# A change to a kernel

A Trainium2 kernel in raw Bass. Each change is traced through the code before it is run; then its result is given, and at the end why.

## The inputs

From the reference program:

~~~python
kernel_name = 'mk_adj_resnorm_d2_adj_r2_edbdba'
_drawn_inputs = setup_inputs
def setup_inputs(seed: int=0):
    np.random.seed(seed)
    _w = jnp.asarray
    def _rec_inputs():
        import jax
        import jax.numpy as jnp
        _gk = jax.random.key(seed)
        x = -0.0005207 + 1.001 * jax.random.normal(jax.random.fold_in(_gk, 1), (8192, 128), jnp.float32)
        _a = jax.random.bernoulli(jax.random.fold_in(_gk, 2), 0.000488281, (8192, 8192))
        _a = jnp.logical_or(_a, jnp.swapaxes(_a, -1, -2))
        _a = jnp.logical_or(_a, jnp.eye(8192, dtype=bool))
        adj = _a.astype(jnp.int32)
        return (x, adj)
    x, adj = _rec_inputs()
    def _L0_gnn_setup():
        import jax, jax.numpy as jnp
        import numpy as np
        ALPHA = 0.2
        MASK_VAL = -9000000000000000.0
        key = jax.random.key(seed)
        k1, k2, k3, k4 = jax.random.split(key, 4)
        N, Fin, Fout = (4096, 128, 128)
        h = jax.random.normal(k1, (N, Fin), dtype=jnp.float32)
        adj = jax.random.randint(k2, (N, N), 0, 2, dtype=jnp.int32)
        W = jax.random.normal(k3, (Fin, Fout), dtype=jnp.float32) * 0.06
        a = jax.random.normal(k4, (2 * Fout, 1), dtype=jnp.float32) * 0.06
        return {'h': h, 'adj': adj, 'W': W, 'a': a}
    _L0_gnn_all = _L0_gnn_setup()
    _L0_gnn_in = {k: v for k, v in _L0_gnn_all.items() if k in ('W', 'a')}
    del _L0_gnn_all
    def _L1_gnn_setup():
        import jax, jax.numpy as jnp
        import numpy as np
        N = 8192
        F_IN = 128
        F_OUT = 128
        key = jax.random.key(seed)
        k1, k2, k3 = jax.random.split(key, 3)
        x = jax.random.normal(k1, (N, F_IN), dtype=jnp.float32)
        adj = jax.random.randint(k2, (N, N), 0, 2, dtype=jnp.int32)
        stdv = np.sqrt(6.0 / (2 * F_IN + F_OUT)).astype(np.float32)
        weight = jax.random.uniform(k3, (2 * F_IN, F_OUT), dtype=jnp.float32, minval=-stdv, maxval=stdv)
        bias = jnp.zeros((F_OUT,), dtype=jnp.float32)
        return {'x': x, 'adj': adj, 'weight': weight, 'bias': bias}
    _L1_gnn_all = _L1_gnn_setup()
    _L1_gnn_in = {k: v for k, v in _L1_gnn_all.items() if k in ('weight', 'bias')}
    del _L1_gnn_all
    return {'x': x, 'adj': adj, 'L0_gnn_W': _L0_gnn_in['W'], 'L0_gnn_a': _L0_gnn_in['a'], 'L1_gnn_weight': _L1_gnn_in['weight'], 'L1_gnn_bias': _L1_gnn_in['bias']}
def setup_inputs(seed=0):
    import zlib
    import numpy as np
    out = dict(_drawn_inputs(seed))
    spreads = {'L1_gnn_bias': (0.0, 0.1)}
    factors = {}
    for name, (base, spread) in spreads.items():
        noise = np.random.default_rng([zlib.crc32(name.encode()), seed]).standard_normal(out[name].shape)
        drawn = base * np.exp(spread * noise) if base else spread * noise
        out[name] = jnp.asarray(drawn.astype(out[name].dtype))
    for name, factor in factors.items():
        out[name] = (out[name] * factor).astype(out[name].dtype)
    return out
~~~

## The kernel

This version passes the check below. Parts that the changes do not touch are left out, as marked.

~~~python
from contextlib import ExitStack
import concourse.bass as bass
from concourse import mybir
ALU = mybir.AluOpType
ACT = mybir.ActivationFunctionType
AX = mybir.AxisListType
F32 = mybir.dt.float32
BF16 = mybir.dt.bfloat16
F16 = mybir.dt.float16
F8 = mybir.dt.float8e4
U16 = mybir.dt.uint16
U8 = mybir.dt.uint8
I32 = mybir.dt.int32
P = 128
BITS = 16
WPT = P // BITS
TPG = 2
GROUP = TPG * P
PAIR = 2
TILES = PAIR * TPG
ROWS = TILES * P
WPR = ROWS // BITS
UNIT = 16
HALF = 8
MASK_SLOTS = 8
EDGE_SLOTS = 4
EDGES = 0x4040
BIG = 2.0 ** 88
X_SCALE = 2.0 ** 11
# ... lines 30 to 34 left out
RING_1 = 4
EPS = 1e-5
ALPHA = 0.2
def adj_resnorm_kernel(nc, x, adj, w0, a0, w1, b1, consts, out):
    N, F = x.shape
    NG = N // GROUP
    NJ = N // P
# ... lines 42 to 48 stand in the diff
    WPU = UNIT * WPR
    NR = N // ROWS
# ... lines 51 to 57 stand in the diff
            return ctx.enter_context(nc.sbuf_tensor(name, shape, dt))
        def sem(name):
            return ctx.enter_context(nc.semaphore(name))
        words = sb("words", [P, NG, NJ * WPR // PAIR], U16)
        factors = sb("factors", [P, 2, NJ, PITCH], F16)
        adj_space = sb("adj_space", [P, N], I32)
        edge_ring = sb("edge_ring", [P, EDGE_SLOTS, UNIT, P], U16)
        level_ring = sb("level_ring", [P, MASK_SLOTS, HALF, P], U16)
# ... lines 66 to 69 left out
        one = sb("one", [P, 24], F32)
        mean_row = sb("mean_row", [P, FD], F32)
        part_sums = sb("part_sums", [P, TPG, ROW], F32)
# ... lines 73 to 79 stand in the diff
        x_sums = sb("x_sums", [P, NX], F32)
        wide_flag = sb("wide_flag", [P, 1], I32)
        top_low = sb("top_low", [P, 4], F32)
        wide_one = sb("wide_one", [P, 8], F32)
        ident = consts_sb[:, 0:P]
        s_col, t_col, t_big, e_col, f_col, u_col, v_col, y_col, uy_col, vy_col, e_den, f_den = \
            (cols[:, k, :] for k in range(12))
# ... lines 87 to 93 stand in the diff
        exp_in = part_sums[:, :, 0:F]
        wh = words[:, NG // 2:, :].rearrange("p g w -> p (g w)").bitcast(F32)[:, 0:NJ * F]\
            .rearrange("p (j f) -> p j f", f=F)
        early = words[:, 2:NG // 2, :].rearrange("p g w -> p (g w)").bitcast(F32)
        sizes, at, early_of = dict(product=3 * UNIT * F, wq=F + 2, w_turn=P, a_sb=2,
# ... lines 99 to 105 left out
        x_t = product[:, 2, 0:2 * XB, :].rearrange("p (k j) f -> p k (j f)", k=2)
        wq, w_turn, a_sb, s_turn, sum_xb = (early_of[n] for n in ("wq", "w_turn", "a_sb", "s_turn", "sum_xb"))
# ... lines 108 to 120 stand in the diff
        consts_in, w0_in, a0_in, w1_in, bias_in = (sem(n) for n in "consts_in w0_in a0_in w1_in bias_in".split())
# ... lines 122 to 131 stand in the diff
        mean_made, mean_ok, one_row_ok = (sem(n) for n in "mean_made mean_ok one_row_ok".split())
        t_top_ok, t_max_ok, wh_one_ok, wh_max_ok = (sem(n) for n in "t_top_ok t_max_ok wh_one_ok wh_max_ok".split())
        neg_ok, y_ok_col, uy_ok, exp_cols_ok, t_big_ok = (sem(n) for n in "neg_ok y_col_ok uy_ok exp_cols_ok t_big_ok".split())
        guard_ok, inv_ok, scale_ok, den_ok, den_hi_ok = (sem(n) for n in "guard_ok inv_ok scale_ok den_ok den_hi_ok".split())
        ef_ok, product_ok, high_ok, e_low_ok, f_low_ok = (
            sem(n) for n in "ef_ok product_ok high_ok e_low_ok f_low_ok".split())
# ... lines 138 to 163 stand in the diff
        s_rows = s_dram[0:NJ, :].rearrange("(g j) p -> g (j p)", g=NG)
        t_row_dram = s_dram[NJ:2 * NJ, :].rearrange("j p -> (j p)")
# ... lines 166 to 183 left out
        def _(sp):
# ... lines 185 to 226 left out
            for k in range(NJ // HALF):
                sp.wait_ge(mask_used, 8 * (NG - 1) + k + 1 + MASK_SLOTS)
                if k == NJ // HALF - 2:
                    load_x(NG - 1)
                    store_x1(NG - 2)
# ... lines 232 to 238 stand in the diff
                sp.wait_ge(w_max, i + 1)
                sp.dma_start(adj_all, adj_rows[i]).then_inc(w_adj_in, 16)
                sp.wait_ge(w_y, i + 1)
                sp.dma_start(rows_x[:, 0, :], x_tile[i]).then_inc(w_x_in, 16)
            with sp.If(wide > 0):
                for k in range(NJ // HALF):
                    sp.wait_ge(parts_in[k], 16)
# ... lines 246 to 248 left out
                sp.sem_inc(w_stored, 32)
                sp.dma_start(t_all, t_row_dram.partition_broadcast(P)).then_inc(w_t_in, 16)
                sp.dma_start(wh_all, wh_dram.rearrange("(j p) f -> p j f", p=P)).then_inc(w_wh_in, 16)
                with sp.Fori(0, NJ) as i:
                    wide_loads(i)
                    sp.wait_ge(w_x1, i + 1)
                    sp.dma_start(x1_tile[i], rows_y[:, 0, :]).then_inc(w_stored, 16)
# ... lines 256 to 276 stand in the diff
            def load_adj(n, c, first=False):
                if not first:
                    pool.wait_ge(packed, UPG * (n - 1) + c + 1)
                    pool.sem_inc(adj_free, 1)
                pool.dma_start(adj_ring[:, c, :, :], adj_tiles[n, :, :, c * COLS:(c + 1) * COLS]).then_inc(adj_in[c], 16)
            pool.memset(minus_half, -0.5).then_inc(half_ok, 1)
# ... lines 283 to 296 left out
            def loads(n, cs):
# ... lines 298 to 315 left out
        def _(act):
# ... lines 317 to 339 left out
            def scores(g, slot, h, first=False):
                if not (first and h < MASK_SLOTS):
                    act.wait_ge(mask_used, 8 * g + h + 1)
                    act.sem_inc(slot_free, 1)
                for j in range(HALF):
                    a = act.activation(level_bytes[:, h % MASK_SLOTS, j, :], s_row[:, slot, :], ACT.Relu,
# ... lines 346 to 366 stand in the diff
                act.wait_ge(s_row_in[slot], 16 * loads)
                for h in range(8):
                    scores(g, slot, h)
                    if second and h == UPG + 1:
# ... lines 371 to 378 stand in the diff
                        copy_words(*next_words[h // 2])
                    if h == 6:
                        exponential(g - 1)
            for c in range(UPG):
# ... lines 383 to 395 left out
                if c == 0:
                    act.wait_ge(uy_ok, 2)
                    act.activation(u_col, uy_col, ACT.Exp).then_inc(exp_cols_ok, 1)
                    act.activation(v_col, vy_col, ACT.Exp).then_inc(exp_cols_ok, 1)
# ... lines 400 to 402 left out
            with act.Fori(2, NR - 1) as n:
                group(PAIR * n, 0, n + 1, {1: (n, 3), 3: (n + 1, 0)})
                group(PAIR * n + 1, 1, n + 1, {1: (n + 1, 1), 3: (n + 1, 2)})
# ... lines 406 to 412 stand in the diff
                with act.Fori(0, NJ) as i:
# ... lines 414 to 417 left out
                    for q in range(NX):
                        act.wait_ge(w_turned, NX * i + q + 1)
                        act.wait_ge(w_sum, NX * i + q + 1)
                        act.activation(prob_t[q % 2], turn_ps[q % 2][:, :], ACT.Copy).then_inc(w_copied, 1)
                    act.wait_ge(w_elu_in, i + 1)
# ... lines 423 to 447 stand in the diff
            pe.sem_inc(mask1_used, RING_1)
            pe.wait_ge(consts_in, 16)
            pe.wait_ge(w0_in, 16)
            pe.transpose(turn_ps[0][:, 0:P], wq[:, 0:F], ident).then_inc(w0_turned, 1)
# ... lines 452 to 500 left out
            def multiply(g, h, factors_in=False, first=False, pack_chunk=None):
                pe.wait_ge(mask_ok, 8 * g + h + 1)
                pe.sem_inc(masks_there, 1)
                for a in range(2 * TPG):
                    b, neg = a // 2, a % 2
# ... lines 506 to 518 stand in the diff
                        if a == 2 * TPG - 1 and j == HALF - 1:
                            m.then_inc(mask_used, 1)
                        if pack_chunk is not None and j % 2:
# ... lines 522 to 524 left out
            def group(g, packs):
                for c in range(UPG):
                    for h in (2 * c, 2 * c + 1):
                        n, pack_chunk = packs.get(c, (0, None)) if h % 2 else (0, None)
                        if pack_chunk is not None:
# ... lines 530 to 535 stand in the diff
                for h in (2 * c, 2 * c + 1):
# ... lines 537 to 545 left out
            with pe.If(is_wide(pe) > 0):
# ... lines 547 to 556 left out
                with pe.Fori(0, NJ) as i:
                    pe.wait_ge(w_exp, 2 * i + 2)
                    pe.wait_ge(w_hidden, i + 1)
                    for q in range(NX):
                        wide_turn(i, q)
                        pe.wait_ge(w_copied, NX * i + q + 3)
                        for j in range(XB):
                            m = pe.matmul(acc[0][:, 0:F], prob_t[q % 2][:, j * P:(j + 1) * P], wh_all[:, XB * q + j, :],
                                          start=(q == 0 and j == 0), stop=(q == NX - 1 and j == XB - 1))
# ... lines 566 to 629 stand in the diff
                weight = 2.0 ** (TILES * (a + 2 * e)) / F8_ONE
                if i:
                    dve.wait_ge(pack_w_ok, i)
                    dve.scalar_tensor_tensor(out=pack_w[:, 0, :], in0=digit, scalar=weight, in1=pack_w[:, 0, :],
                                             op0=ALU.mult, op1=ALU.add).then_inc(pack_w_ok, 1)
# ... lines 635 to 696 left out
            def unpack(n, q, c, ring, slot):
                src = row_words[:, n, c * WPU:(c + 1) * WPU].rearrange("p (j w) -> p j w", j=UNIT)
                for b in range(TPG):
                    for a in range(2):
                        k = TILES * a + TPG * q + b
                        at = b * (P // 2) + a * WPR
                        to = ring[:, slot, :, at:at + WPR]
                        if k < 7:
                            d = dve.tensor_scalar(to, src, 6 - k, EDGES, ALU.logical_shift_left, ALU.bitwise_and)
                        else:
                            d = dve.tensor_scalar(to, src, k - 6, EDGES, ALU.logical_shift_right, ALU.bitwise_and)
                return d
# ... lines 709 to 719 left out
            dve.tensor_scalar(y_col, s_col, t_max, None, ALU.add).then_inc(y_ok_col, 1)
# ... lines 721 to 726 stand in the diff
            dve.wait_ge(den_hi_ok, 2)
            for k, den in enumerate((e_den, f_den)):
                dve.tensor_tensor(factors[:, k, :, ROW - 1], den, factors[:, k, :, F], ALU.subtract)\
# ... lines 730 to 762 left out
            def low_of(n, done):
                c, k = n // 2, n % 2
                js = slice(c * UNIT, (c + 1) * UNIT)
                dve.wait_ge(high_ok, n + 1)
                dve.tensor_tensor(factors[:, k, js, FD:FD + F], product[:, n % 3, :, :], factors[:, k, js, 0:F],
# ... lines 768 to 783 stand in the diff
                dve.tensor_tensor(nd, nd, row_sums[:, :, FD:ROW], ALU.add).then_inc(nd_ok, 1)
            def fill_empty(g):
                dve.wait_ge(flag_ok, g + 1)
# ... lines 787 to 797 left out
            def elu_and_residual(g, first=False):
                dve.wait_ge(exp_ok, g + 1)
                dve.scalar_tensor_tensor(out=hidden, in0=hidden, scalar=0.0, in1=exp_in, op0=ALU.max, op1=ALU.add)\
                    .then_inc(elu_ok, 1)
                dve.wait_ge(elu_ok, g + 1)
                dve.wait_ge(rows_in, 16 * (g + 1))
                if not first:
# ... lines 805 to 815 stand in the diff
                dve.tensor_scalar(flag, row_sums[:, :, F], 0.0, None, ALU.is_equal).then_inc(flag_ok, 1)
# ... lines 817 to 842 stand in the diff
                if 1 in joins:
# ... lines 844 to 869 left out
            with dve.Fori(2, NR - 1) as n:
                group(n, 0, {0: (n + 1, 0), 3: (n + 1, 1)})
# ... lines 872 to 911 stand in the diff
            fill_empty(NG - 1)
# ... lines 913 to 919 stand in the diff
                STEPS = 18
# ... lines 921 to 952 left out
                dve.bn_stats(stats[:, 0, :], rows_y[:, 0, :]).then_inc(w_stats, 1)
                dve.wait_ge(ones_ok, 1)
                dve.wait_ge(w_stats, i + 1)
                dve.bn_aggr(mv[:, 0, :], stats[:, 0, :]).then_inc(w_mv, TPG)
                dve.wait_ge(w_rstd, TPG * (i + 1))
                dve.tensor_scalar(rows_y[:, 0, :], rows_y[:, 0, :], mv[:, 0, 0:1], rstd[:, 0:1],
# ... lines 959 to 965 stand in the diff
                dve.wait_ge(w_t_in, 16)
                dve.sem_inc(w_hidden, 1)
# ... lines 968 to 990 stand in the diff
    from concourse import mybir as _mybir
# ... lines 992 to 1007 left out
~~~

## The check

Each version is built for the chip and then run in the instruction-level simulator with its race detector on. The run must end, and the outputs must be finite and agree with the reference within bounds. A version can fail by a data race, a semaphore race, a deadlock, NaN or inf, wrong values, a read of memory that it has not written, or a refusal by the build. The simulator fills memory that was never written with NaN and refuses most reads of bytes that still belong to an earlier tile. The race detector takes semaphore waits and drains, with what follows from them, as order. Queue order serves between TensorE's matmuls and transposes, except in the row-tile case below; on another engine it does not order a compute instruction's write after an earlier compute instruction's read, whatever the distance. It also counts as data races, when nothing orders them, two engines on one PSUM bank and 32-partition quadrant, reads included; two matmuls from different row tiles of one tiling mode into one bank and quadrant; and two Pool instructions in which different Q7 cores both read or both write the same 16 partitions, the cores being counted from each operand's start partition. A wait on an engine's compute instruction covers its earlier compute instructions. Most reads of SBUF or PSUM bytes last written under another tensor's name are refused, padding included.

## Change 1, to the kernel above

~~~diff
--- before.py
+++ after.py
@@ -42,7 +42,9 @@
     UPG = NJ // UNIT
     FD = F + 1
     ROW = 2 * FD
-    PITCH = ROW + (-ROW) % 8
+    WIDE_ROW = ROW + 1
+    PITCH = WIDE_ROW + (-WIDE_ROW) % 8
+    PARTS = 2 * F
     XB = 4
     NX = NJ // XB
     COLS = UNIT * P
@@ -51,7 +53,7 @@
     s_dram = nc.dram_tensor("s_and_t", [2 * NJ, P], F32, kind="Internal").ap()
     wh_dram = nc.dram_tensor("wh_rows", [N, F], F32, kind="Internal").ap()
     x1_dram = nc.dram_tensor("x1_rows", [N, F], F32, kind="Internal").ap()
-    parts_dram = nc.dram_tensor("x1_parts", [N, ROW], F16, kind="Internal").ap()
+    parts_dram = nc.dram_tensor("x1_parts", [N, PARTS], F16, kind="Internal").ap()
     ctx = ExitStack()
     with ctx:
         def sb(name, shape, dt):
@@ -73,7 +75,7 @@
         row_sums = sb("row_sums", [P, TPG, ROW], F32)
         rows_x = sb("rows_x", [P, TPG, F], F32)
         rows_y = sb("rows_y", [P, TPG, F], F32)
-        parts = sb("parts", [P, TPG, ROW], F16)
+        parts = sb("parts", [P, TPG, PARTS], F16)
         stats = sb("stats", [P, TPG, 6], F32)
         mv = sb("mv", [P, TPG, 2], F32)
         wh_top = sb("wh_top", [P, NX], F32)
@@ -87,7 +89,8 @@
         t_max, _, wh_max, wh_one, neg_t, neg_ft, inv_wh, scale_e, ones, sum_x = (one[:, k:k + 1] for k in range(10))
         t_max, t_spread = top_low[:, 2:3], wide_one[:, 7:8]
         half_max, row_max, neg_max, half_sum, row_sum = (wide_one[:, a:b] for a, b in ((0, 2), (2, 3), (3, 4), (4, 6), (6, 7)))
-        minus_half, inv_den, flag, var_eps, rstd, minus_mean, shift = (one[:, k:k + 2] for k in range(10, 24, 2))
+        minus_half, inv_den, flag, var_eps, rstd, pos_edges = (one[:, k:k + 2] for k in range(10, 22, 2))
+        degree, inv_degree = y_col, uy_col
         nd = row_sums[:, :, 0:FD]
         hidden = row_sums[:, :, 0:F]
         scaled = row_sums[:, :, FD:FD + F]
@@ -108,13 +111,15 @@
         adj_ring = adj_space[:, :].bitcast(U8).rearrange("p (s t c) -> p s t c", s=ADJ_SLOTS, t=TILES)
         joined = adj_space[:, :].rearrange("p (s t c) -> p s t c", s=ADJ_SLOTS, t=TILES)
         row_words = words[:, :, :].rearrange("p (n q) w -> p n (q w)", q=PAIR)
-        ring_1 = adj_space[:, :].bitcast(U16)[:, 0:RING_1 * UNIT * P]\
-            .rearrange("p (s j r) -> p s j r", s=RING_1, j=UNIT)
+        ring_1 = adj_space[:, :].bitcast(U16).rearrange("p (s j r) -> p s j r", s=RING_1, j=UNIT)
         ring_1_bytes = ring_1.bitcast(F8)
         late = edge_ring[:, 0, :, :].rearrange("p j r -> p (j r)").bitcast(F32)
         w1_sb = late[:, 0:2 * F].rearrange("p (k o) -> p k o", k=2)
         bias_row = late[:, 2 * F:3 * F]
-        turned = level_ring[:, 0, :, :].rearrange("p j r -> p (j r)").bitcast(F32)[:, 0:2 * TPG * P]
+        last = level_ring[:, :, :, :].rearrange("p s j r -> p (s j r)").bitcast(F32)
+        x1_turned, sums_turned = (last[:, k * TILES * P:(k + 1) * TILES * P] for k in range(2))
+        x1_in, y_ring = (last[:, k * 2 * TILES * F:(k + 1) * 2 * TILES * F].rearrange("p (s b f) -> p s b f", s=2, b=TILES)
+                         for k in (1, 2))
         acc = [ctx.enter_context(nc.psum_tensor(f"acc{k}", [P, 512], F32)) for k in range(2 * TPG)]
         pack_ps = [ctx.enter_context(nc.psum_tensor(f"pack_ps{k}", [P, 512], F32)) for k in range(2)]
         turn_ps = [ctx.enter_context(nc.psum_tensor(f"turn_ps{k}", [P, 512], F32)) for k in range(2)]
@@ -122,10 +127,10 @@
         x_in_sem = [sem(f"x_in{k}") for k in range(NX // 2)]
         adj_in = [sem(f"adj_in{c}") for c in range(ADJ_SLOTS)]
         s_row_in = [sem("s_row_in0"), sem("s_row_in1")]
-        rows_in, rows1_in = sem("rows_in"), sem("rows1_in")
+        rows_in, rows1_in = sem("rows_in"), [sem("rows1_in0"), sem("rows1_in1")]
         parts_in = [sem(f"parts_in{k}") for k in range(NJ // HALF)]
         s_out, x1_out, parts_out, y_out = (sem(n) for n in "s_out x1_out parts_out y_out".split())
-        pack_w_ok, ones_ok, half_ok, tail_ok = (sem(n) for n in "pack_w_ok ones_ok half_ok tail_ok".split())
+        pack_w_ok, ones_ok, half_ok = (sem(n) for n in "pack_w_ok ones_ok half_ok".split())
         w0_turned, w_turn_ok, wa_made, wa_ok = (sem(n) for n in "w0_turned w_turn_ok wa_made wa_ok".split())
         x_turned, x_t_ok, wh_made, wh_ok, top_ok = (sem(n) for n in "x_turned x_t_ok wh_made wh_ok top_ok".split())
         s_turned, s_turn_ok, sum_x_ok, sum_xb_ok = (sem(n) for n in "s_turned s_turn_ok sum_x_ok sum_xb_ok".split())
@@ -138,26 +143,27 @@
         joined_tiles, joined_ok, packed, words_ok, unpacked = (sem(n) for n in "joined_tiles joined_ok packed words_ok unpacked".split())
         score_ok, mask_ok, mask_used, acc_done, neg_ready = (sem(n) for n in "score_ok mask_ok mask_used acc_done neg_ready".split())
         slot_free, masks_there, sums_read, adj_free = (sem(n) for n in "slot_free masks_there sums_read adj_free".split())
-        pos_copied, neg_added, nd_ok, flag_ok, full_ok, inv_den_ok, hidden_ok, exp_in_ok, exp_ok, elu_ok = (
-            sem(n) for n in "pos_copied neg_added nd_ok flag_ok full_ok inv_den_ok hidden_ok exp_in_ok exp_ok elu_ok".split())
-        y_ok, stats_ok, mv_ok, var_ok, rstd_ok, minus_ok, shift_ok, x1_ok, high_part, low_part = (
-            sem(n) for n in "y_ok stats_ok mv_ok var_ok rstd_ok minus_ok shift_ok x1_ok high_part low_part".split())
-        fill_ok, relu_ok, scaled_ok = sem("fill_ok"), sem("relu_ok"), sem("scaled_ok")
+        pos_scaled, neg_added, nd_ok, flag_ok, full_ok, inv_den_ok, hidden_ok, exp_in_ok, exp_ok, elu_ok = (
+            sem(n) for n in "pos_scaled neg_added nd_ok flag_ok full_ok inv_den_ok hidden_ok exp_in_ok exp_ok elu_ok".split())
+        y_ok, stats_ok, mv_ok, var_ok, rstd_ok, x1_ok, high_part, low_part = (
+            sem(n) for n in "y_ok stats_ok mv_ok var_ok rstd_ok x1_ok high_part low_part".split())
         (low_ok, spread_ok, wide_ok, wh_saved, wh_out, w_t_in, w_wh_in, w_adj_in, w_x_in, w_stored, w_parts_in, w_step,
          w_max, w_exp, w_turned, w_copied, w_sum, w_hidden, w_elu_in, w_elu, w_y, w_stats, w_mv, w_var, w_rstd, w_x1, w_high,
          w_low, w_masks) = (sem(n) for n in (
             "low_ok spread_ok wide_ok wh_saved wh_out w_t_in w_wh_in w_adj_in w_x_in w_stored w_parts_in w_step "
             "w_max w_exp w_turned w_copied w_sum w_hidden w_elu_in w_elu w_y w_stats w_mv w_var w_rstd w_x1 w_high "
             "w_low w_masks").split())
-        mask1_ok, mask1_used, acc1_done, copied1, nd1_ok, inv1_ok, mean1_ok, turned1, turned1_ok, proj1_ok, xb1_ok = (
-            sem(n) for n in ("mask1_ok mask1_used acc1_done copied1 nd1_ok inv1_ok mean1_ok turned1 turned1_ok "
-                             "proj1_ok xb1_ok").split())
+        mask1_ok, mask1_used, sum_copied, inv1_ok, turned1, turned1_ok, proj_x_ok, proj1_ok, biased, xb1_ok = (
+            sem(n) for n in ("mask1_ok mask1_used sum_copied inv1_ok turned1 turned1_ok proj_x_ok "
+                             "proj1_ok biased xb1_ok").split())
+        edge_col_ok, degree_ok = sem("edge_col_ok"), sem("degree_ok")
         y1_ok, stats1_ok, mv1_ok, var1_ok, rstd1_ok, out_ok = (
             sem(n) for n in "y1_ok stats1_ok mv1_ok var1_ok rstd1_ok out_ok".split())
         x_tiles = x.rearrange("(j p) f -> p j f", p=P)
         adj_tiles = adj.rearrange("(n t p) c -> n p t c", n=NR, t=TILES)
         out_rows = out.rearrange("(g b p) f -> g p b f", g=NG, p=P)
         x_rows = x.rearrange("(g b p) f -> g p b f", g=NG, p=P)
+        x1_blocks = x1_dram.rearrange("(n b p) f -> n p b f", n=NR, p=P)
         x1_rows = x1_dram.rearrange("(g b p) f -> g p b f", g=NG, p=P)
         parts_rows = parts_dram.rearrange("(g b p) f -> g p b f", g=NG, p=P)
         parts_tiles = parts_dram.rearrange("(j p) f -> p j f", p=P)
@@ -232,7 +238,7 @@
                 if k == NJ // HALF - 1:
                     store_x1(NG - 1)
                 sp.wait_ge(parts_out, 16 * GPH * (k + 1))
-                sp.dma_start(factors[:, 0, HALF * k:HALF * (k + 1), 0:ROW], parts_tiles[:, HALF * k:HALF * (k + 1), :])\
+                sp.dma_start(factors[:, 0, HALF * k:HALF * (k + 1), 0:PARTS], parts_tiles[:, HALF * k:HALF * (k + 1), :])\
                     .then_inc(parts_in[k], 16)
             sp.wait_ge(x1_out, 16 * NG)
             def wide_loads(i):
@@ -256,21 +262,26 @@
                     sp.wait_ge(w_low, i + 1)
                     sp.dma_start(parts_tile[i], parts[:, 0, :]).then_inc(w_stored, 16)
                 sp.wait_ge(w_stored, 32 * (NJ + 1))
-                sp.dma_start(factors[:, 0, :, 0:ROW], parts_tiles).then_inc(w_parts_in, 16)
-            def rows_1(g):
-                sp.dma_start(rows_x[:, :, :], x1_rows[g]).then_inc(rows1_in, 16)
-            def store_1(g):
-                sp.wait_ge(out_ok, TPG * (g + 1))
-                sp.dma_start(out_rows[g], rows_y[:, :, :]).then_inc(y_out, 16)
-            rows_1(0)
+                sp.dma_start(factors[:, 0, :, 0:PARTS], parts_tiles).then_inc(w_parts_in, 16)
+            def rows_1(n, slot, first=False):
+                if not first:
+                    sp.wait_ge(turned1, n - 1)
+                    sp.wait_ge(biased, n - 1)
+                sp.dma_start(x1_in[:, slot, :, :], x1_blocks[n]).then_inc(rows1_in[slot], 16)
+            def store_1(n, slot):
+                for q in range(PAIR):
+                    sp.wait_ge(out_ok, TPG * (PAIR * n + q + 1))
+                    sp.dma_start(out_rows[PAIR * n + q], y_ring[:, slot, TPG * q:TPG * (q + 1), :]).then_inc(y_out, 16)
+            rows_1(0, 0, True)
+            rows_1(1, 1, True)
             sp.dma_start(w1_sb, w1.rearrange("(k f) o -> f k o", k=2)).then_inc(w1_in, 16)
             sp.dma_start(bias_row, b1.partition_broadcast(P)).then_inc(bias_in, 16)
-            with sp.Fori(1, NG) as g:
-                sp.wait_ge(turned1, g)
-                sp.wait_ge(xb1_ok, g)
-                rows_1(g)
-                store_1(g - 1)
-            store_1(NG - 1)
+            with sp.Fori(1, NR // 2) as m:
+                for slot in range(2):
+                    rows_1(2 * m + slot, slot)
+                    store_1(2 * m + slot - 2, slot)
+            store_1(NR - 2, 0)
+            store_1(NR - 1, 1)
             sp.wait_ge(y_out, 16 * NG)
         @block.gpsimd
         def _(pool):
@@ -346,21 +357,12 @@
                                        bias=t_big[:, h * HALF + j:h * HALF + j + 1], scale=-BIG,
                                        saturate=False)
                 a.then_inc(score_ok, 1)
-            def copy_positive(g, first=False):
-                if not first:
-                    act.wait_ge(elu_ok, g)
-                for b in range(TPG):
-                    act.wait_ge(acc_done, 3 * g + 2 * b + 1)
-                    act.activation(part_sums[:, b, :], acc[2 * b][:, 0:ROW], ACT.Copy,
-                                   scale=u_col[:, bass.ds(TPG * g + b, 1)]).then_inc(pos_copied, 1)
             def exponential(g):
                 act.wait_ge(exp_in_ok, g + 1)
                 act.activation(exp_in, exp_in, ACT.Exp).then_inc(exp_ok, 1)
             def high_parts(g, first=False):
                 act.wait_ge(x1_ok, TPG * (g + 1))
-                if first:
-                    act.wait_ge(tail_ok, 2)
-                else:
+                if not first:
                     act.wait_ge(parts_out, 16 * g)
                 act.activation(parts[:, :, 0:F], rows_y[:, :, :], ACT.Copy, scale=X_SCALE).then_inc(high_part, 1)
             def group(g, slot, loads, next_words, before_last=None, second=False):
@@ -371,8 +373,6 @@
                         act.wait_ge(wh_saved, 1)
                         act.wait_ge(e_low_ok, UPG)
                         act.wait_ge(f_low_ok, UPG)
-                    if h == 2:
-                        copy_positive(g - 1, second)
                     if h == UPG and not second:
                         high_parts(g - 2, before_last)
                     if h % 2 and h // 2 in next_words:
@@ -406,7 +406,6 @@
             group(NG - 2, 0, NR, {1: (NR - 1, 3)})
             group(NG - 1, 1, NR, {})
             high_parts(NG - 2)
-            copy_positive(NG - 1)
             exponential(NG - 1)
             high_parts(NG - 1)
             with act.If(is_wide(act) > 0):
@@ -423,25 +422,25 @@
                     act.activation(mean_row[:, 0:F], mean_row[:, 0:F], ACT.Exp).then_inc(w_elu, 1)
                     act.wait_ge(w_x1, i + 1)
                     act.activation(parts[:, 0, 0:F], rows_y[:, 0, :], ACT.Copy, scale=X_SCALE).then_inc(w_high, 1)
-            def copy_sums(g, first=False):
-                if first:
-                    act.wait_ge(elu_ok, NG)
-                else:
-                    act.wait_ge(nd1_ok, g)
-                act.wait_ge(acc1_done, g + 1)
-                act.activation(part_sums[:, 0, :], acc[0][:, 0:ROW], ACT.Copy).then_inc(copied1, 1)
-                act.wait_ge(mask1_used, UPG * (g + 1) + RING_1)
-                act.activation(part_sums[:, 1, :], acc[1][:, 0:ROW], ACT.Copy).then_inc(copied1, 1)
-            def copy_turned_1(g, first=False):
-                act.wait_ge(turned1, g + 1)
+            def copy_turned_1(n, first=False):
+                act.wait_ge(turned1, n + 1)
                 if not first:
-                    act.wait_ge(proj1_ok, g)
-                act.activation(turned, turn_ps[0][:, :], ACT.Copy).then_inc(turned1_ok, 1)
-            copy_sums(0, True)
-            copy_turned_1(0, True)
-            with act.Fori(1, NG) as g:
-                copy_sums(g)
-                copy_turned_1(g)
+                    act.wait_ge(proj_x_ok, n)
+                act.activation(x1_turned, turn_ps[0][:, :], ACT.Copy).then_inc(turned1_ok, 1)
+            def copy_sums(n, slot, first=False):
+                act.wait_ge(mask1_used, UPG * (n + 1) + RING_1)
+                if not first:
+                    act.wait_ge(proj1_ok, PAIR * n)
+                for q in range(PAIR):
+                    cs = slice(q * GROUP, (q + 1) * GROUP)
+                    act.activation(sums_turned[:, cs], pack_ps[slot][:, cs], ACT.Copy).then_inc(sum_copied, 1)
+            for n in range(2):
+                copy_turned_1(n, n == 0)
+                copy_sums(n, n, n == 0)
+            with act.Fori(1, NR // 2) as m:
+                for slot in range(2):
+                    copy_turned_1(2 * m + slot)
+                    copy_sums(2 * m + slot, slot)
         @block.tensor
         def _(pe):
             pe.sem_inc(mask_used, MASK_SLOTS)
@@ -506,13 +505,13 @@
                     if factors_in and a < 2:
                         pe.wait_ge((e_low_ok, f_low_ok)[neg], h // 2 + 1)
                     if h == 0 and not first:
-                        pe.wait_ge(neg_added if neg else pos_copied, TPG * (g - 1) + b + 1)
+                        pe.wait_ge(neg_added if neg else pos_scaled, TPG * (g - 1) + b + 1)
                         pe.sem_inc(sums_read, 1)
                     for j in range(HALF):
                         jj = h * HALF + j
                         mask = level_bytes[:, h % MASK_SLOTS, j, b * P:(b + 1) * P] if neg else \
                             edge_bytes[:, (h // 2) % EDGE_SLOTS, (h % 2) * HALF + j, b * P:(b + 1) * P]
-                        m = pe.matmul(acc[a][:, 0:ROW], mask, factors[:, neg, jj, 0:ROW],
+                        m = pe.matmul(acc[a][:, 0:WIDE_ROW], mask, factors[:, neg, jj, 0:WIDE_ROW],
                                       start=(jj == 0), stop=(jj == NJ - 1))
                         if h == 7 and a < 2 * TPG - 1 and j == HALF - 1:
                             m.then_inc(acc_done, 1)
@@ -530,6 +529,7 @@
                             packable(n, pack_chunk)
                         multiply(g, h, pack_chunk=pack_chunk)
             pe.wait_ge(den_hi_ok, 4)
+            pe.wait_ge(edge_col_ok, 1)
             for c in range(UPG):
                 if c < UPG - 1:
                     pack_bits(c + 1)
@@ -566,64 +566,69 @@
                         m.then_inc(w_sum, 1)
                 pe.wait_ge(w_parts_in, 16)
                 pe.wait_ge(w_masks, UPG)
-            def multiply_1(g, c, first=False):
-                pe.wait_ge(mask1_ok, UPG * g + c + 1)
+            def multiply_1(n, slot, c, first=False):
+                if c == 0 and not first:
+                    pe.wait_ge(sum_copied, PAIR * (n - 1))
+                    pe.sem_inc(sums_read, 1)
+                pe.wait_ge(mask1_ok, UPG * n + c + 1)
                 pe.sem_inc(masks_there, 1)
-                for b in range(TPG):
-                    if c == 0 and first:
-                        pe.wait_ge(neg_added if b else pos_copied, TPG * (NG - 1) + 1)
-                    elif c == 0:
-                        pe.wait_ge(copied1, TPG * (g - 1) + b + 1)
-                        pe.sem_inc(sums_read, 1)
-                    for j in range(UNIT):
-                        jj = c * UNIT + j
-                        if first and b == 0 and j % HALF == 0:
-                            pe.wait_ge(parts_in[jj // HALF], 16)
-                        m = pe.matmul(acc[b][:, 0:ROW], ring_1_bytes[:, c, j, b * P:(b + 1) * P], factors[:, 0, jj, 0:ROW],
-                                      start=(jj == 0), stop=(jj == NJ - 1))
-                    if c == UPG - 1 and b == 0:
-                        m.then_inc(acc1_done, 1)
+                for j in range(UNIT):
+                    jj = c * UNIT + j
+                    if first and j % HALF == 0 and slot == 0:
+                        pe.wait_ge(parts_in[jj // HALF], 16)
+                    for part in range(2):
+                        m = pe.matmul(pack_ps[slot][:, :], factors[:, 0, jj, part * F:(part + 1) * F],
+                                      ring_1_bytes[:, c, j, :], start=(jj == 0 and part == 0),
+                                      stop=(jj == NJ - 1 and part == 1))
                 m.then_inc(mask1_used, 1)
-            def turn_rows(g, first=False):
-                pe.wait_ge(mean1_ok, TPG * (g + 1))
-                pe.wait_ge(rows1_in, 16 * (g + 1))
+            def turn_rows(n, slot, loads, first=False):
+                pe.wait_ge(rows1_in[slot], 16 * loads)
                 if not first:
-                    pe.wait_ge(turned1_ok, g)
-                for k, rows in enumerate((hidden, rows_x)):
-                    for b in range(TPG):
-                        m = pe.transpose(turn_ps[0][:, (TPG * k + b) * P:(TPG * k + b + 1) * P], rows[:, b, :], ident)
+                    pe.wait_ge(turned1_ok, n)
+                for b in range(TILES):
+                    m = pe.transpose(turn_ps[0][:, b * P:(b + 1) * P], x1_in[:, slot, b, :], ident)
                 m.then_inc(turned1, 1)
-            def project(g, first=False):
-                pe.wait_ge(turned1_ok, g + 1)
+            def project_x(n, first=False):
+                pe.wait_ge(turned1_ok, n + 1)
                 if first:
                     pe.wait_ge(w1_in, 16)
                 else:
-                    pe.wait_ge(y1_ok, g)
-                for b in range(TPG):
-                    for k in range(2):
-                        m = pe.matmul(turn_ps[1][:, b * F:(b + 1) * F],
-                                      turned[:, (TPG * k + b) * P:(TPG * k + b + 1) * P], w1_sb[:, k, :],
-                                      start=(k == 0), stop=(k == 1))
-                m.then_inc(proj1_ok, 1)
-            def group_1(g, first=False, second=False):
+                    pe.wait_ge(xb1_ok, n)
+                for b in range(TILES):
+                    m = pe.matmul(turn_ps[1][:, b * F:(b + 1) * F], x1_turned[:, b * P:(b + 1) * P], w1_sb[:, 1, :],
+                                  start=True, stop=True)
+                m.then_inc(proj_x_ok, 1)
+            def project_sums(n, first=False):
+                if first:
+                    pe.wait_ge(neg_added, TPG * NG)
+                else:
+                    pe.wait_ge(y1_ok, PAIR * n)
+                for q in range(PAIR):
+                    pe.wait_ge(sum_copied, PAIR * n + q + 1)
+                    for b in range(TPG * q, TPG * (q + 1)):
+                        m = pe.matmul(acc[0][:, b * F:(b + 1) * F], sums_turned[:, b * P:(b + 1) * P], w1_sb[:, 0, :],
+                                      start=True, stop=True)
+                    m.then_inc(proj1_ok, 1)
+            def block_1(n, slot, loads, first=False, second=False):
                 for c in range(UPG):
-                    multiply_1(g, c, first)
+                    multiply_1(n, slot, c, first or second)
                     if c == 0 and not first:
-                        turn_rows(g - 1, second)
-                    if c == 1 and not first:
-                        project(g - 1, second)
-            group_1(0, first=True)
-            group_1(1, second=True)
-            with pe.Fori(2, NG) as g:
-                group_1(g)
-            turn_rows(NG - 1)
-            project(NG - 1)
+                        project_sums(n - 1, second)
+                    if c == 1:
+                        turn_rows(n, slot, loads, first)
+                    if c == 2:
+                        project_x(n, first)
+            pe.wait_ge(words_ok, UPG * NR)
+            block_1(0, 0, 1, first=True)
+            block_1(1, 1, 1, second=True)
+            with pe.Fori(1, NR // 2) as m:
+                for slot in range(2):
+                    block_1(2 * m + slot, slot, m + 1)
+            project_sums(NR - 1)
         @block.vector
         def _(dve):
             dve.memset(ones, 1.0).then_inc(ones_ok, 1)
             dve.memset(mean_row[:, F:FD], 1.0).then_inc(one_row_ok, 1)
-            dve.memset(parts[:, :, F:FD], 1.0).then_inc(tail_ok, 1)
-            dve.memset(parts[:, :, ROW - 1:ROW], 0.0).then_inc(tail_ok, 1)
             dve.wait_ge(consts_in, 16)
             for i, (a, e) in enumerate(((0, 0), (0, 1), (1, 0), (1, 1))):
                 digit = ident.rearrange("p (a w e) -> p a w e", a=2, e=2)[:, a, :, e]
@@ -721,6 +726,7 @@
             dve.wait_ge(den_ok, 2)
             for k, den in enumerate((e_den, f_den)):
                 dve.tensor_copy(factors[:, k, :, F], den).then_inc(den_hi_ok, 1)
+            dve.memset(factors[:, :, :, ROW:WIDE_ROW], 1.0).then_inc(edge_col_ok, 1)
             dve.wait_ge(y_ok_col, 1)
             dve.tensor_scalar(uy_col, y_col, 1.0 - ALPHA, 0.0, ALU.mult, ALU.min).then_inc(uy_ok, 1)
             dve.tensor_scalar(vy_col, y_col, ALPHA - 1.0, 0.0, ALU.mult, ALU.min).then_inc(uy_ok, 1)
@@ -768,16 +774,25 @@
                                   ALU.subtract)\
                     .then_inc(done, 1)
             def add_negative(g, first=False):
-                if not first:
+                if first:
+                    dve.wait_ge(exp_cols_ok, 4)
+                else:
                     dve.wait_ge(y_ok, g)
                 for b in range(TPG):
-                    dve.wait_ge(pos_copied, TPG * g + b + 1)
+                    tile = bass.ds(TPG * g + b, 1)
+                    dve.wait_ge(acc_done, 3 * g + 2 * b + 1)
+                    dve.tensor_copy(pos_edges[:, b:b + 1], acc[2 * b][:, ROW:WIDE_ROW])
+                    dve.tensor_scalar(part_sums[:, b, :], acc[2 * b][:, 0:ROW], u_col[:, tile], None, ALU.mult)\
+                        .then_inc(pos_scaled, 1)
                     if b == 0:
                         dve.wait_ge(acc_done, 3 * g + 2)
                     else:
                         dve.wait_ge(mask_used, 8 * (g + 1) + MASK_SLOTS)
+                    dve.wait_ge(pos_scaled, TPG * g + b + 1)
+                    dve.tensor_tensor(degree[:, tile], acc[2 * b + 1][:, ROW:WIDE_ROW], pos_edges[:, b:b + 1], ALU.add)\
+                        .then_inc(degree_ok, 1)
                     dve.scalar_tensor_tensor(out=row_sums[:, b, :], in0=acc[2 * b + 1][:, 0:ROW],
-                                             scalar=v_col[:, bass.ds(TPG * g + b, 1)], in1=part_sums[:, b, :],
+                                             scalar=v_col[:, tile], in1=part_sums[:, b, :],
                                              op0=ALU.mult, op1=ALU.add).then_inc(neg_added, 1)
             def add_low_sums(g):
                 dve.wait_ge(neg_added, TPG * (g + 1))
@@ -805,11 +820,11 @@
                     dve.wait_ge(x1_out, 16 * g)
                 dve.scalar_tensor_tensor(out=rows_y[:, :, :], in0=hidden, scalar=-1.0, in1=rows_x[:, :, :],
                                          op0=ALU.add, op1=ALU.add).then_inc(y_ok, 1)
-                statistics(g, stats_ok)
+                statistics(g, rows_y, y_ok, stats_ok)
                 aggregate(g, stats_ok, mv_ok)
             def low_parts(g):
                 dve.wait_ge(high_part, g + 1)
-                dve.scalar_tensor_tensor(out=parts[:, :, FD:FD + F], in0=rows_y[:, :, :], scalar=X_SCALE,
+                dve.scalar_tensor_tensor(out=parts[:, :, F:PARTS], in0=rows_y[:, :, :], scalar=X_SCALE,
                                          in1=parts[:, :, 0:F], op0=ALU.mult, op1=ALU.subtract).then_inc(low_part, 1)
             def find_empty(g):
                 dve.wait_ge(nd_ok, g + 1)
@@ -817,26 +832,26 @@
             def invert_sum(g):
                 dve.wait_ge(full_ok, g + 1)
                 dve.reciprocal(inv_den, row_sums[:, :, F]).then_inc(inv_den_ok, 1)
-            def statistics(g, stats_sem, rows_ok=None):
-                dve.wait_ge(y_ok if rows_ok is None else rows_ok, g + 1)
+            def statistics(g, rows, rows_ok, stats_sem):
+                dve.wait_ge(rows_ok, g + 1)
                 for b in range(TPG):
-                    d = dve.bn_stats(stats[:, b, :], rows_y[:, b, :])
+                    d = dve.bn_stats(stats[:, b, :], rows[:, b, :])
                 d.then_inc(stats_sem, 1)
             def aggregate(g, stats_sem, mv_sem):
                 dve.wait_ge(ones_ok, 1)
                 dve.wait_ge(stats_sem, g + 1)
                 for b in range(TPG):
                     dve.bn_aggr(mv[:, b, :], stats[:, b, :]).then_inc(mv_sem, 1)
-            def normalise(g, rstd_sem, done):
+            def normalise(g, rows, rstd_sem, done):
                 dve.wait_ge(rstd_sem, TPG * (g + 1))
                 for b in range(TPG):
-                    dve.tensor_scalar(rows_y[:, b, :], rows_y[:, b, :], mv[:, b, 0:1], rstd[:, b:b + 1],
+                    dve.tensor_scalar(rows[:, b, :], rows[:, b, :], mv[:, b, 0:1], rstd[:, b:b + 1],
                                       ALU.subtract, ALU.mult).then_inc(done, 1)
             def group(n, q, joins, second=False, third=False):
                 g = PAIR * n + q
                 masks(n, q, 0)
                 if not second:
-                    normalise(g - 2, rstd_ok, x1_ok)
+                    normalise(g - 2, rows_y, rstd_ok, x1_ok)
                 if 0 in joins:
                     join(*joins[0])
                 masks(n, q, 1, "sums", second)
@@ -872,40 +887,52 @@
                 group(n, 1, {0: (n + 1, 2), 3: (n + 1, 3)})
             group(NR - 1, 0, {})
             group(NR - 1, 1, {})
-            normalise(NG - 2, rstd_ok, x1_ok)
+            normalise(NG - 2, rows_y, rstd_ok, x1_ok)
             low_parts(NG - 2)
-            def masks_1(n, q, c):
-                dve.wait_ge(mask1_used, UPG * (PAIR * n + q) + c + 1)
-                unpack(n, q, c, ring_1, c).then_inc(mask1_ok, 1)
-            def means_1(g, first=False):
-                dve.wait_ge(copied1, TPG * (g + 1))
-                if not first:
-                    dve.wait_ge(turned1, g)
-                dve.tensor_tensor(nd, part_sums[:, :, 0:FD], part_sums[:, :, FD:ROW], ALU.add).then_inc(nd1_ok, 1)
-                dve.wait_ge(nd1_ok, g + 1)
-                dve.reciprocal(inv_den, row_sums[:, :, F]).then_inc(inv1_ok, 1)
-                dve.wait_ge(inv1_ok, g + 1)
-                for b in range(TPG):
-                    dve.tensor_scalar(hidden[:, b, :], hidden[:, b, :], inv_den[:, b:b + 1], 1.0 / X_SCALE,
-                                      ALU.mult, ALU.mult).then_inc(mean1_ok, 1)
-            def add_bias(g, first=False):
-                dve.wait_ge(rows1_in, 16 * (g + 1))
+            def unpack_1(n, c):
+                src = row_words[:, n, c * WPU:(c + 1) * WPU].rearrange("p (j w) -> p j w", j=UNIT)
+                for t in range(TILES):
+                    for a in range(2):
+                        k = TILES * a + t
+                        at = t * (P // 2) + a * WPR
+                        to = ring_1[:, c, :, at:at + WPR]
+                        if k < 7:
+                            d = dve.tensor_scalar(to, src, 6 - k, EDGES, ALU.logical_shift_left, ALU.bitwise_and)
+                        else:
+                            d = dve.tensor_scalar(to, src, k - 6, EDGES, ALU.logical_shift_right, ALU.bitwise_and)
+                return d
+            def masks_1(n, c):
+                dve.wait_ge(mask1_used, UPG * n + c + 1)
+                unpack_1(n, c).then_inc(mask1_ok, 1)
+            def add_x(n, slot, loads, first=False, second=False):
+                dve.wait_ge(rows1_in[slot], 16 * loads)
                 if first:
                     dve.wait_ge(bias_in, 16)
-                else:
-                    dve.wait_ge(y_out, 16 * g)
-                dve.tensor_tensor(rows_y[:, :, :], rows_x[:, :, :], bias_row[:, :].unsqueeze(1).to_broadcast([P, TPG, F]),
-                                  ALU.add).then_inc(xb1_ok, 1)
-            def output_1(g):
-                dve.wait_ge(xb1_ok, g + 1)
+                elif not second:
+                    dve.wait_ge(y_out, 16 * PAIR * (n - 1))
+                y = y_ring[:, slot, :, :]
+                dve.tensor_tensor(y, x1_in[:, slot, :, :], bias_row.unsqueeze(1).to_broadcast([P, TILES, F]),
+                                  ALU.add).then_inc(biased, 1)
+                dve.wait_ge(biased, n + 1)
+                dve.wait_ge(proj_x_ok, n + 1)
+                dve.tensor_tensor(y, turn_ps[1][:, :].rearrange("p (b f) -> p b f", b=TILES), y, ALU.add)\
+                    .then_inc(xb1_ok, 1)
+            def output_1(n, q, slot):
+                g = PAIR * n + q
+                rows = y_ring[:, slot, TPG * q:TPG * (q + 1), :]
+                dve.wait_ge(xb1_ok, n + 1)
                 dve.wait_ge(proj1_ok, g + 1)
-                dve.tensor_tensor(rows_y[:, :, :], turn_ps[1][:, 0:TPG * F].rearrange("p (b f) -> p b f", b=TPG),
-                                  rows_y[:, :, :], ALU.add).then_inc(y1_ok, 1)
-                statistics(g, stats1_ok, y1_ok)
+                for b in range(TPG):
+                    d = dve.scalar_tensor_tensor(out=rows[:, b, :], in0=acc[0][:, (TPG * q + b) * F:(TPG * q + b + 1) * F],
+                                                 scalar=inv_degree[:, bass.ds(TPG * g + b, 1)], in1=rows[:, b, :],
+                                                 op0=ALU.mult, op1=ALU.add)
+                d.then_inc(y1_ok, 1)
+                statistics(g, rows, y1_ok, stats1_ok)
                 aggregate(g, stats1_ok, mv1_ok)
-                normalise(g, rstd1_ok, out_ok)
+            def normalise_1(n, q, slot):
+                normalise(PAIR * n + q, y_ring[:, slot, TPG * q:TPG * (q + 1), :], rstd1_ok, out_ok)
             for c in range(UPG):
-                masks_1(0, 0, c)
+                masks_1(0, c)
             add_negative(NG - 1)
             add_low_sums(NG - 1)
             find_empty(NG - 1)
@@ -913,7 +940,7 @@
             invert_sum(NG - 1)
             divide(NG - 1)
             elu_and_residual(NG - 1)
-            normalise(NG - 1, rstd_ok, x1_ok)
+            normalise(NG - 1, rows_y, rstd_ok, x1_ok)
             low_parts(NG - 1)
             def wide_tile(i):
                 steps = [0]
@@ -959,7 +986,7 @@
                                   ALU.subtract, ALU.mult).then_inc(w_x1, 1)
                 dve.wait_ge(w_x1, i + 1)
                 dve.wait_ge(w_high, i + 1)
-                dve.scalar_tensor_tensor(out=parts[:, 0, FD:FD + F], in0=rows_y[:, 0, :], scalar=X_SCALE,
+                dve.scalar_tensor_tensor(out=parts[:, 0, F:PARTS], in0=rows_y[:, 0, :], scalar=X_SCALE,
                                          in1=parts[:, 0, 0:F], op0=ALU.mult, op1=ALU.subtract).then_inc(w_low, 1)
                 assert steps[0] == STEPS
             with dve.If(is_wide(dve) > 0):
@@ -968,23 +995,32 @@
                 with dve.Fori(0, NJ) as i:
                     wide_tile(i)
                 for c in range(UPG):
-                    unpack(0, 0, c, ring_1, c).then_inc(w_masks, 1)
-            dve.wait_ge(x1_out, 16 * NG)
-            def group_1(n, q, first=False):
-                g = PAIR * n + q
+                    unpack_1(0, c).then_inc(w_masks, 1)
+            dve.wait_ge(degree_ok, TPG * NG)
+            dve.reciprocal(inv_degree, degree).then_inc(inv1_ok, 1)
+            dve.wait_ge(inv1_ok, 1)
+            dve.tensor_scalar(inv_degree, inv_degree, 1.0 / X_SCALE, None, ALU.mult).then_inc(inv1_ok, 1)
+            dve.wait_ge(inv1_ok, 2)
+            def block_1(n, slot, loads, first=False, second=False):
                 for c in range(UPG):
-                    if c == UPG // 2:
-                        means_1(g - 1, first)
-                        add_bias(g - 1, first)
-                    masks_1(n, q, c)
-                output_1(g - 1)
-            group_1(0, 1, first=True)
-            with dve.Fori(1, NR) as n:
-                group_1(n, 0)
-                group_1(n, 1)
-            means_1(NG - 1)
-            add_bias(NG - 1)
-            output_1(NG - 1)
+                    masks_1(n, c)
+                    if c == 2:
+                        add_x(n - 1, 1 - slot, loads, first, second)
+                output_1(n - 1, 0, 1 - slot)
+                normalise_1(n - 1, 0, 1 - slot)
+                output_1(n - 1, 1, 1 - slot)
+                normalise_1(n - 1, 1, 1 - slot)
+            block_1(1, 1, 1, first=True)
+            block_1(2, 0, 1, second=True)
+            block_1(3, 1, 2)
+            with dve.Fori(2, NR // 2) as m:
+                block_1(2 * m, 0, m)
+                block_1(2 * m + 1, 1, m + 1)
+            add_x(NR - 1, 1, NR // 2)
+            output_1(NR - 1, 0, 1)
+            normalise_1(NR - 1, 0, 1)
+            output_1(NR - 1, 1, 1)
+            normalise_1(NR - 1, 1, 1)
 def kernel(x, adj, L0_gnn_W, L0_gnn_a, L1_gnn_weight, L1_gnn_bias):
     import numpy as _np
     import concourse.bacc as _bacc
~~~

### Trace

**Step 1. Hunks in order.**
- Constants: WIDE_ROW=259, PITCH stays 264, PARTS=256. parts_dram and parts lose their ones and zero columns.
- Views: pos_edges is one[:, 20:22]; degree is y_col and inv_degree is uy_col. ring_1 takes all of adj_space. level_ring is viewed as x1_turned, sums_turned, x1_in and y_ring.
- Semaphores: rows1_in is split by slot. sum_copied, proj_x_ok, biased, edge_col_ok, degree_ok and pos_scaled are new.
- SP: 512-row blocks in two slots, with stores from y_ring on y_out.
- ACT: copy_positive is gone; copy_turned_1 and copy_sums are per block.
- PE: WIDE_ROW columns in layer 0. Layer 1 sums go transposed into pack_ps[slot], x projections into turn_ps[1], sum projections into acc[0].
- DVE: a memset of the count column, positive scaling and degree in add_negative, unpack_1, add_x, output_1 and normalise_1.

**Step 2. Shapes.**
N=8192, NJ=64, NG=32, NR=16, UPG=4. adj_space holds 16384 U16, and 4 slots × 16 × 256 fills it exactly. In unpack_1, `at = t * (P // 2) + a * WPR` runs 0, 32, ... 224 with WPR=32, so 256 words give 512 mask bytes. level_ring is 8·8·128 U16 = 4096 F32. The views end at 512, 1024, 2048 and 3072, so they fit and do not overlap. The pack_ps output is 128 × 512 fp32, one full bank.

**Step 3. Is the degree on the same scale as the sums?**
Both layers' edge masks come from EDGES 0x4040. The count column is multiplied by 1.0 and x parts by X_SCALE. The mask value cancels in the ratio, and `1.0 / X_SCALE` removes the rest. The lines making the positive and negative masks are left out; u and v scaling already needs them disjoint. The identity in adj keeps the degree nonzero.

**Step 4. Are y_col and uy_col free when degree and inv_degree are written?**
Group 0 waits `exp_cols_ok, 4`. The ACT instructions behind it wait `uy_ok, 2`, whose DVE producers read y_col. That orders the first degree write after those reads. inv_degree is written only after all of layer 0. The other two exp_cols_ok increments are left out.

**Step 5. Do moved accumulator reads stay ordered?**
For g, tile b=0 waits acc_done 3g+1 before acc[0], then 3g+2 before acc[1]. Tile b=1 waits 3g+3, then mask_used 8(g+1)+8. PE's next group waits pos_scaled 2g+b+1 or neg_added of the same index. The unincremented tensor_copy precedes the incrementing tensor_scalar and is covered by it. PE already needed add_negative at h=0 through neg_added, so the new wait adds no cycle visible here. part_sums is rewritten after `y_ok, g`, which follows the elu read. pos_edges reuse is covered by that wait too.

**Step 6. Is reused level_ring memory free?**
SP waits `x1_out, 16 * NG` before rows_1(0). The last x1 depends on add_negative(31), which waited for all mask_used, so PE has left level_ring. ACT writes x1_turned after turned1, which follows rows1_in. ring_1 writes depend on the final words having been unpacked, after their packing; the waits inside masks are left out. PE also waits `words_ok, UPG * NR` = 64 before taking pack_ps.

**Step 7. Slots and load counts.**
Load n waits turned1 and biased at n-1, which cover block n-2 in that slot. PE uses loads m+1 for n=2m+slot. DVE gives add_x(0,0,1), (1,1,1), (2,0,2), (3,1,2), (4,0,3), and finally (15,1,8). All agree. pack_ps[slot] in block n waits sum_copied 2(n-1), covering block n-2. Before sums_turned is overwritten, ACT waits proj1_ok 2n.

**Step 8. Can PE and DVE meet in acc[0]?**
project_sums(n) runs q=0: it waits sum_copied 2n+1, writes acc[0][:, 0:256] and increments proj1_ok to 2n+1. For q=1 it waits only `pe.wait_ge(sum_copied, PAIR * n + q + 1)` and writes acc[0][:, 256:512].
output_1(n, 0) waits xb1_ok n+1 and `dve.wait_ge(proj1_ok, g + 1)`, with g+1 = 2n+1, then reads acc[0][:, 0:256].
Take n=0. PE waits neg_added 64 and sum_copied 1, writes columns 0–255 and makes proj1_ok 1. DVE may then read them. PE waits sum_copied 2, raised by ACT, and writes columns 256–511. ACT's second copy waits on nothing from output_1. All 512 fp32 columns are one 2 KiB bank, and both accesses cover all quadrants. Under the Trainium skill's "PSUM — Partial Sum Buffer", a TensorE write and a VectorE read collide there even on disjoint columns.

**Step 9. Does another wait order the pair?**
Before output_1(0, 0), DVE has done masks_1(1, 3), which waits mask1_used 8. The initial 4 plus block 0's 4 units satisfy that. project_sums(0) comes after multiply_1(1, 0), whose increment makes 9, so that wait does not cover it. xb1_ok reaches 1 through proj_x_ok 1, raised in block 0, before these matmuls. The y1_ok wait stands only before q=0 of the next block. In a middle case, n=7, proj1_ok 15 releases the read while PE needs only sum_copied 16. The final project_sums(15) has the same gap. The pair is unordered in every block.

**Step 10. Stores on y_out.**
add_x(2) waits y_out 32, meant for block 0's two stores. DVE has already raised out_ok to 8 through normalise_1(1, 1), so SP may have issued block 1's stores. Nothing made SP wait for block 0's completion: rows_1(3) waits turned1 and biased at 2, and add_x(1) skips y_out. One block 0 increment plus one from block 1 can therefore reach 32. "DMA: Bandwidth & Descriptors" says issue order on a queue does not give completion order. This is a semaphore race as well, met two blocks later.

**Step 11. Remaining places.**
project_x waits `xb1_ok, n` before rewriting turn_ps[1], and DVE reads that bank only after all four matmuls. turn_ps[0] waits turned1_ok. ACT's half reads of pack_ps begin after mask1_used marks the whole block finished. These close.

**Step 12. Weighing.**
Two faults stand. The acc[0] pair is unordered from block 0 and in every later block. The shared y_out count first becomes ambiguous at add_x(2). The forecast is a data race report on the acc[0] bank, between the q=1 projection matmuls and the DVE read of the q=0 half.

Verdict before the run: it fails with a data race (chance of passing: 5 in 100).

### Result

The version failed with a data race.

~~~text
PsumBankConflict: PSUM bank conflict (core 0): DVE READ(acc0) and the earlier PE WRITE(acc0) both use PSUM bank 0, partitions 0-31, and nothing orders them: the earlier instruction is PE instruction #9712 and engine DVE is only synchronized with PE instructions through #9710.
Prior Instruction I-4976 :  PE Matmult out=[dt.float32@acc0_set+384:[[512, 128], [1, 128]]] in=[dt.float32@edge_ring_set:[[4096, 128], [1, 128]], dt.float32@level_ring_set+896:[[4096, 128], [1, 128]]] start_tensor_calc=True stop_tensor_calc=True tile_size=(128, 128) tile_position=(0, 0)  update:S[proj1_ok]++1
Current Instruction I-7081 : DVE TensorScalarPtr wait:S[proj1_ok]>=1 out=[dt.float32@level_ring_set+2048:[[4096, 128], [1, 128]]] in=[dt.float32@acc0_set:[[512, 128], [1, 128]], dt.float32@cols_set+512:[[768, 128], [1, 1]], dt.float32@level_ring_set+2048:[[4096, 128], [1, 128]]] op0=AluOpType.mult reverse0=False op1=AluOpType.add reverse1=False apply_transpose=False is_tensor_scalar_addr=False is_scalar_tensor_tensor=True is_tensor_tensor_scan=False negate_second_output=False 
~~~

## Trying a fix

Steps 8 and 9 found it: PE #9712, the `acc0_set+384` projection, is unordered with DVE I-7081, released by `proj1_ok` 1. Each q needs its own bank, which keeps the early release. Step 10's `y_out` ambiguity needs one count per slot.

~~~diff
--- before.py
+++ after.py
@@ -130,5 +130,6 @@
         rows_in, rows1_in = sem("rows_in"), [sem("rows1_in0"), sem("rows1_in1")]
         parts_in = [sem(f"parts_in{k}") for k in range(NJ // HALF)]
-        s_out, x1_out, parts_out, y_out = (sem(n) for n in "s_out x1_out parts_out y_out".split())
+        s_out, x1_out, parts_out = (sem(n) for n in "s_out x1_out parts_out".split())
+        y_out = [sem("y_out0"), sem("y_out1")]
         pack_w_ok, ones_ok, half_ok = (sem(n) for n in "pack_w_ok ones_ok half_ok".split())
         w0_turned, w_turn_ok, wa_made, wa_ok = (sem(n) for n in "w0_turned w_turn_ok wa_made wa_ok".split())
@@ -272,5 +273,5 @@
                 for q in range(PAIR):
                     sp.wait_ge(out_ok, TPG * (PAIR * n + q + 1))
-                    sp.dma_start(out_rows[PAIR * n + q], y_ring[:, slot, TPG * q:TPG * (q + 1), :]).then_inc(y_out, 16)
+                    sp.dma_start(out_rows[PAIR * n + q], y_ring[:, slot, TPG * q:TPG * (q + 1), :]).then_inc(y_out[slot], 16)
             rows_1(0, 0, True)
             rows_1(1, 1, True)
@@ -283,5 +284,6 @@
             store_1(NR - 2, 0)
             store_1(NR - 1, 1)
-            sp.wait_ge(y_out, 16 * NG)
+            for slot in range(2):
+                sp.wait_ge(y_out[slot], 16 * NR)
         @block.gpsimd
         def _(pool):
@@ -607,5 +609,5 @@
                     pe.wait_ge(sum_copied, PAIR * n + q + 1)
                     for b in range(TPG * q, TPG * (q + 1)):
-                        m = pe.matmul(acc[0][:, b * F:(b + 1) * F], sums_turned[:, b * P:(b + 1) * P], w1_sb[:, 0, :],
+                        m = pe.matmul(acc[q][:, b * F:(b + 1) * F], sums_turned[:, b * P:(b + 1) * P], w1_sb[:, 0, :],
                                       start=True, stop=True)
                     m.then_inc(proj1_ok, 1)
@@ -910,5 +912,5 @@
                     dve.wait_ge(bias_in, 16)
                 elif not second:
-                    dve.wait_ge(y_out, 16 * PAIR * (n - 1))
+                    dve.wait_ge(y_out[slot], 16 * PAIR * (loads - 1))
                 y = y_ring[:, slot, :, :]
                 dve.tensor_tensor(y, x1_in[:, slot, :, :], bias_row.unsqueeze(1).to_broadcast([P, TILES, F]),
@@ -924,5 +926,5 @@
                 dve.wait_ge(proj1_ok, g + 1)
                 for b in range(TPG):
-                    d = dve.scalar_tensor_tensor(out=rows[:, b, :], in0=acc[0][:, (TPG * q + b) * F:(TPG * q + b + 1) * F],
+                    d = dve.scalar_tensor_tensor(out=rows[:, b, :], in0=acc[q][:, (TPG * q + b) * F:(TPG * q + b + 1) * F],
                                                  scalar=inv_degree[:, bass.ds(TPG * g + b, 1)], in1=rows[:, b, :],
                                                  op0=ALU.mult, op1=ALU.add)
~~~

The q=1 matmuls now write `acc[1]` while DVE reads `acc[0]`; `y1_ok` at 2n still guards both banks before reuse. Each store slot receives 32 per block, so `loads - 1` earlier blocks give the waited count, and each slot ends at 256. One semaphore is added, but the change removed more than it added. A left-out use of `y_out`, or a later hidden fault, is the remaining risk. Chance of passing: 83 in 100.

The patched version passed the check.

The run confirms that the patched version, not run on a chip, passes with `acc[q]` and a store count per slot. The patch cures the bank fault and keeps the early release of q=0; it gives up only the use of `acc[1]` and one semaphore. The `y_out` hunks close step 10's race by the code's order, but no run tested them alone.

## Why change 1 failed

Two engines may not use one PSUM bank and 32-partition quadrant at once, even at disjoint columns; the check and the Trainium skill's PSUM page both say so. The original `project` raised `proj1_ok` once, after all its matmuls into `turn_ps[1]`, and the next group's `project` waited for `y1_ok`.

A chip can meet this fault: the page measured wrong read data and error status 1004 when such accesses overlap. Neither version was run on a chip, so the effect here is not known.

For the stores, an increment that a wait did not count is safe only if ordered after the wait or after the counted increments. The original `add_bias(g)` waited for `y_out` 16·g, every store issued so far, and the next store needed `out_ok` raised after that wait.

The trace in hindsight. Step 8 decided it and step 9 closed the other waits. Step 10's second fault recounts: add_x(2) waits 16·2·1 = 32, while out_ok can already be 8, so block 1's stores may count. The failing run stopped at the bank conflict and did not report that fault. Steps 3, 4, 5 and 6 leaned partly on left-out lines: the mask making, two `exp_cols_ok` increments, add_negative's place in the group, and the waits inside masks. The passing run showed no fault there, though it prints none of those lines.

To carry over. When one completion signal for a PSUM result is split into several, check that the part released to the reader shares no bank and quadrant with later matmuls that do not wait for that read; disjoint columns are not enough.
